# A change to a kernel

A Trainium2 kernel in raw Bass. Each change is traced through the code before it is run; then its result is given, and at the end why.

## The inputs

From the reference program:

~~~python
kernel_name = 'mk_gnn_ffn_d1_gnn_r32_a14cb3'
~~~

The reference program's inputs, by name, type and shape:

~~~text
x: float32 [3125, 256]
src: int32 [50000]
dst: int32 [50000]
edge_attr_194: float32 [50000, 194]
L0_gnn_Wq1: float32 [256, 256]
L0_gnn_bq1: float32 [256]
L0_gnn_Wk1: float32 [256, 256]
L0_gnn_bk1: float32 [256]
L0_gnn_Wv1: float32 [256, 256]
L0_gnn_bv1: float32 [256]
L0_gnn_We1: float32 [194, 256]
L0_gnn_Ws1: float32 [256, 256]
L0_gnn_bs1: float32 [256]
L0_gnn_Wq2: float32 [256, 256]
L0_gnn_bq2: float32 [256]
L0_gnn_Wk2: float32 [256, 256]
L0_gnn_bk2: float32 [256]
L0_gnn_Wv2: float32 [256, 256]
L0_gnn_bv2: float32 [256]
L0_gnn_We2: float32 [194, 256]
L0_gnn_Ws2: float32 [256, 256]
L0_gnn_bs2: float32 [256]
L0_ffn_Wg: float32 [256, 8]
L0_ffn_bg: float32 [8]
L0_ffn_W1: float32 [8, 256, 512]
L0_ffn_b1: float32 [8, 512]
L0_ffn_W2: float32 [8, 512, 256]
L0_ffn_b2: float32 [8, 256]
~~~

## The kernel

This version passes the check below. Parts that the changes do not touch are left out, as marked.

~~~python
from contextlib import ExitStack
import numpy as np
import concourse.bass as bass
from concourse import mybir
from concourse.alu_op_type import AluOpType as ALU
P = 128
N, D, H, C = 3125, 256, 4, 64
NB = -(-N // P)
NP = NB * P
E_REAL, ED = 50000, 194
T = 392
EDGES = T * P
WIN = P // 2
NW = -(-N // WIN)
LAST_NODE = NW * WIN - 1
S = T + NW - 1
# ... lines 17 to 21 left out
HW = C + 1
ROW = H * HW + H
MAXAT = H * HW
KAT, VAT = 8, 8 + D
SLOT = VAT + D
NULL = S * WIN
# ... lines 28 to 38 stand in the diff
AX = mybir.AxisListType
F32 = mybir.dt.float32
BF16 = mybir.dt.bfloat16
I32 = mybir.dt.int32
U32 = mybir.dt.uint32
ds = bass.ds
class Chain:
    def __init__(self, eng, sem, passed=None):
        self.eng, self.sem, self.passed, self.base, self.n = eng, sem, passed, 0, 0
    def after(self, ins, alone=False):
        ins.then_inc(self.sem, 1)
        self.n += 1
        if alone:
            wait_alone(self.eng, self.sem, self.base + self.n, self.passed)
        else:
            self.eng.wait_ge(self.sem, self.base + self.n)
# ... lines 55 to 57 left out
def kernel_program(nc, a):
    with ExitStack() as ctx:
        dram = lambda name, shape: nc.dram_tensor(name, shape, F32, kind="Internal").ap()
        tables = {"kv": dram("kv_table", (NP, 2 * D)), "skip": dram("skip_table", (NP, D)),
                  "part": dram("partials", (NULL + 1 + T, ROW))}
        scratch = lambda name, shape, dt: nc.dram_tensor(name, shape, dt, kind="Internal").ap()
        tables.update(local=scratch("local_dst", (S, P), BF16), flags=scratch("new_flags", (S, 2 * P), BF16),
                      slots=scratch("slot_rows", (2, S), I32))
        tables.update(z=dram("z_table", (NP + P, D)))
        keep = lambda name, shape, dt=F32: ctx.enter_context(nc.sbuf_tensor(name, shape, dt))
# ... lines 68 to 72 left out
        s_last = [ctx.enter_context(nc.semaphore(f"lastRows{i}")) for i in range(2)]
        s_later = [ctx.enter_context(nc.semaphore(f"laterBlocks{i}")) for i in range(2)]
        edges = ctx.enter_context(ExitStack())
        flags = lambda name, shape, dt=F32: edges.enter_context(nc.sbuf_tensor(name, shape, dt))
        k.update(q=flags("q", [P, 2 * NB, D]), dst_col=flags("dst_col", [P, S]),
                 last_col=flags("last_col", [P, S]), src_col=flags("src_col", [P, S], U32),
                 flags=flags("flags", [4 * G, HALVES, 2, P], BF16), slots=flags("slots", [1, 2, S], I32),
                 at_n=flags("at_n", [P, WIN]), own_n=flags("own_n", [P, 1]),
                 dlb=flags("dlb", [P, T], I32), dlc=flags("dlc", [CR, CH], I32), node=flags("node", [P, NB]),
                 cum=flags("cum", [P, NB + 1]), down=flags("down", [P, P]), wrap=flags("wrap", [P, P]))
# ... lines 83 to 86 left out
        with ExitStack() as ahead:
            early = lambda name, shape: ahead.enter_context(nc.sbuf_tensor(name, shape, F32))
            k.update(skip=early("skip1", [P, NB, D]), w2nd=early("w2nd", [P, 2, 4 * D]),
                     bias2nd=early("bias2nd", [P, 4 * D]))
            chain_pass(nc, a, tables, k, 1, s_last[0], k["skip"], s_later[0],
                       ((k["w2nd"], a["w2"].rearrange("(c p) n -> p c n", p=P)),
                        (k["bias2nd"], a["bias2"][None, :].to_broadcast([P, 4 * D]))), places=True)
            node_blocks(nc, a, tables, k, "middle", loads, s_later=s_later[0])
        edge_pass(nc, a, tables, k, 2, loads, s_last[1])
        edges.close()
        k.update(x1=keep("x1", [P, NB, D]), scratch=keep("scratch", [P, NB, D]),
                 w1=keep("w1", [P, XN, 2, XH]), w2=keep("w2", [P, XN, HC, D]), b1=keep("b1", [P, XN, XH]),
                 b2=keep("b2", [P, XN, D]))
        s_wx = ctx.enter_context(nc.semaphore("expertWeights"))
        weights = expert_weights(a, k)
# ... lines 102 to 107 stand in the diff
def expert_weights(a, k):
    w = []
    for e in range(XN):
        w.append((k["w1"][:, e], a["w1x"][e].rearrange("(c p) h -> p c h", p=P)))
        w.append((k["w2"][:, e], a["w2x"][e].rearrange("(c p) d -> p c d", p=P)))
    for e in range(XN):
        w.append((k["b1"][:, e], a["b1"][e:e + 1].to_broadcast([P, XH])))
        w.append((k["b2"][:, e], a["b2"][e:e + 1].to_broadcast([P, D])))
# ... lines 116 to 122 left out
    def sem(name):
        mine.append(nc.alloc_semaphore(prefix + name))
        return mine[-1]
    return sem
class EdgeLoads:
    def __init__(self, nc, a, tables, k, layer):
        self.nc, self.a, self.tables, self.k, self.layer = nc, a, tables, k, layer
        self.ctx = ExitStack()
    def __enter__(self):
        nm = f"e{self.layer}_"
        sb = lambda name, shape, dt=F32: self.ctx.enter_context(self.nc.sbuf_tensor(nm + name, shape, dt))
        sem = semaphores(self.nc, self.ctx, nm + "load_")
# ... lines 135 to 140 left out
        self.s_ft = [[sem(f"features{i}_{p}") for p in range(PAIRS)] for i in range(2)]
# ... lines 142 to 169 left out
def setup_and_first(nc, a, tables, k, loads):
    with ExitStack() as ctx:
        sb = lambda name, shape, dt=F32: ctx.enter_context(nc.sbuf_tensor("su_" + name, shape, dt))
        sem = lambda name: ctx.enter_context(nc.semaphore("su_" + name))
        node_i, node = sb("node_i", [P, NB], I32), k["node"]
        ends, ended = sb("ends", [P, T]), sb("ended", [P, 2, T])
        tile, idx = sb("tile", [P, NB]), sb("idx", [P, 2], U32)
        inside, upto = sb("inside", [P, 2, P], I32), sb("upto", [P, 2, P])
        part = sb("part", [P, NB])
        down, wrap, cum = k["down"], k["wrap"], k["cum"]
# ... lines 180 to 196 left out
        s_last, s_pool, s_v, s_ended, s_idx, s_counted, s_cum, s_null, s_nulled, s_ppassed = (
            sem(n) for n in ("lastLoaded", "pool", "vec", "ended", "idx", "counted", "cum", "null", "nulled", "ppassed"))
        s_slot, s_slots, s_slotrows, s_cut, s_spill, s_back, s_turnA, s_copied, s_turnB, s_source = (
            sem(n) for n in ("slot", "slots", "slotRows", "cut", "spilled", "reloaded", "turnA", "copied", "turnB",
# ... lines 201 to 206 left out
        def load_last(sp):
            sp.dma_start(dfb[:], a["dst_first"][None, :].to_broadcast([P, T])).then_inc(s_last, 16)
            sp.dma_start(dlb[:], a["dst_last"][None, :].to_broadcast([P, T])).then_inc(s_last, 16)
            for buffer, name in ((dlc, "dst_last_cols"), (dfc, "dst_first_cols"), (dbc, "dst_before_cols")):
                sp.dma_start(buffer[:], a[name]).then_inc(s_last, 16)
        def spill(sp):
            sp.wait_ge(s_slots, 1)
            by_row = lambda table: table.rearrange("(r c) x -> r c x", c=SC)
            sp.dma_start(tables["slots"][0].rearrange("(r c) -> r c", c=SC), t_u[:]).then_inc(s_spill, 16)
            sp.dma_start(tables["slots"][1].rearrange("(r c) -> r c", c=SC), w_i[:]).then_inc(s_spill, 16)
# ... lines 217 to 220 left out
            sp.dma_start(tables["part"][NULL:NULL + 1], null[:]).then_inc(s_nulled, 16)
        def reload(sp):
            sp.wait_ge(s_spill, 64)
            sp.dma_start(k["slots"][:], tables["slots"][None]).then_inc(s_back, 16)
# ... lines 225 to 233 left out
        def pool_work(pool):
            c = Chain(pool, s_pool)
            iota = lambda out, pattern, base, ch: c.after(nc.gpsimd.iota(
                out, pattern=pattern, base=base, channel_multiplier=ch, allow_small_or_imprecise_dtypes=True))
# ... lines 238 to 244 left out
            c.after(nc.gpsimd.affine_select(out=k["ident"][:], in_=k["ident"][:], compare_op=ALU.not_equal,
                                            fill=1.0, base=0, pattern=[[-1, P]], channel_multiplier=1))
# ... lines 247 to 254 left out
            c.after(nc.gpsimd.affine_select(out=k["tri"][:], in_=k["ones"][:], compare_op=ALU.is_ge, fill=0.0,
                                            base=0, pattern=[[1, P]], channel_multiplier=-1))
            c.after(nc.gpsimd.memset(down[:], 0.0))
            c.after(nc.gpsimd.affine_select(out=down[:], in_=down[:], compare_op=ALU.not_equal, fill=1.0,
                                            base=1, pattern=[[-1, P]], channel_multiplier=1))
            c.after(nc.gpsimd.memset(wrap[:], 0.0))
            c.after(nc.gpsimd.affine_select(out=wrap[:], in_=wrap[:], compare_op=ALU.not_equal, fill=1.0,
                                            base=-(P - 1), pattern=[[-1, P]], channel_multiplier=1))
            assert c.n == 14
        def pool_step(pool, j, s, use):
# ... lines 265 to 269 left out
            nc.gpsimd.indirect_dma_start(inside[:, s], None, a["dst"].rearrange("(t e) -> t e", e=P),
                                         bass.IndirectOffsetOnAxis(idx[:, s:s + 1], 0)).then_inc(s_rows[s], 16)
        def slot_rows(v, c):
            v.wait_ge(s_last, 80)
            c.after(nc.vector.tensor_single_scalar(dfb[:], dfb[:], 6, ALU.arith_shift_right))
            v.wait_ge(s_pool, 5)
# ... lines 276 to 288 left out
            nc.vector.tensor_scalar(base_w[:], wfs[:], float(WIN), None, ALU.mult).then_inc(s_slots, 1)
# ... lines 290 to 306 left out
        def vector_start(v):
# ... lines 308 to 317 left out
            v.wait_ge(s_pool, 6)
            c.after(nc.vector.tensor_tensor(k["chain_rows"][:, 0], dlc[:], tile64[:], ALU.add))
            c.after(nc.vector.tensor_tensor(k["chain_rows"][:, 1], dfc[:], tile64[:], ALU.add))
# ... lines 321 to 323 left out
        def count_inside(v, j, s, use):
            v.wait_ge(s_rows[s], use * 16)
            nc.vector.tensor_scalar(upto[:, s], inside[:, s], node[:, at(j)], 0.0, ALU.is_le, ALU.add,
                                    accum_out=part[:, at(j)]).then_inc(s_counted, 1)
# ... lines 328 to 346 left out
        def vector_end(v, c):
# ... lines 348 to 351 left out
            c.after(nc.vector.scalar_tensor_tensor(out=cum[:, 1:NB + 1], in0=tile[:], scalar=float(P), in1=part[:],
                                                   op0=ALU.mult, op1=ALU.add))
        def tensor_start(te):
            te.wait_ge(s_pool, 8)
# ... lines 356 to 370 left out
            "vector_start": vector_start, "vector_step": vector_step, "vector_turned": vector_turned,
            "vector_end": vector_end, "tensor_start": tensor_start, "tensor_turns": tensor_turns})
def each(eng, step, n=NB, ring=2, peel=1):
    for j in range(peel * ring + 1):
        step(j, j % ring, j // ring + 1)
    with eng.Fori(peel, (n - 1) // ring - 1) as it:
        for i in range(ring):
            step(it * ring + (1 + i), (1 + i) % ring, it + ((1 + i) // ring + 1))
    for j in range(n - ring, n):
        step(j, j % ring, j // ring + 1)
def later(j, ring=2):
    return not isinstance(j, int) or j >= ring
def block_of(ap, j):
    if isinstance(j, int):
        return ap[:, j]
    return ap[:, ds(j, 1)].rearrange("p o d -> p (o d)")
def blocks(table):
# ... lines 388 to 390 left out
def node_blocks(nc, a, tables, k, kind, loads, beside=None, s_later=None):
    gather, norm = kind == "middle", kind == "first"
    with ExitStack() as ctx:
        sb = lambda name, shape, dt=F32: ctx.enter_context(nc.sbuf_tensor(kind + "_" + name, shape, dt))
        sem = lambda name: ctx.enter_context(nc.semaphore(kind + "_" + name))
# ... lines 396 to 398 left out
        s_w, s_vec, s_z, s_turn, s_zT, s_mm, s_out = (
            sem(n) for n in ("weights", "vec", "z", "turned", "zT", "products", "outs"))
        s_in = [sem(f"in{i}") for i in range(2)]
        s_passed, s_ppassed = sem("passed"), sem("ppassed")
        if gather:
            skip, part = k["skip"], sb("part", [P, 2, ROW])
            den, joined = sb("den", [P, H]), sb("joined", [P, D])
            s_part = [sem(f"part{i}") for i in range(2)]
# ... lines 407 to 426 left out
        block = ctx.enter_context(nc.Block())
        @block.sync
        def _(sp):
            if norm:
                beside["load_last"](sp)
                sp.dma_start(xin[:, 0:3], blocks(a["x"])[:, 0:3]).then_inc(s_in[0], 16)
                sp.dma_start(w[:], a["w1"].rearrange("(c p) n -> p c n", p=P)).then_inc(s_w, 16)
                sp.dma_start(bias[:], a["bias1"][None, :].to_broadcast([P, 4 * D])).then_inc(s_w, 16)
                sp.dma_start(xin[:, 3:NB], blocks(a["x"])[:, 3:NB]).then_inc(s_in[1], 16)
            else:
                sp.dma_start(x_in[:, 0:8], blocks(a["x"])[:, 0:8]).then_inc(s_in[0], 16)
                sp.dma_start(x_in[:, 8:NB], blocks(a["x"])[:, 8:NB]).then_inc(s_in[1], 16)
# ... lines 439 to 463 left out
        def _(pool):
            if beside:
                beside["pool_work"](pool)
            def part_rows(j, s):
                if j >= 2:
                    pool.wait_ge(s_vec, (j - 1) * FRONT)
                nc.gpsimd.indirect_dma_start(part[:, s], None, tables["part"],
                                             bass.IndirectOffsetOnAxis(k["rows"][:, j:j + 1], 0)
                                             ).then_inc(s_part[s], 16)
            def add_x(j, s):
                if j == 0:
                    pool.wait_ge(s_in[0], 16)
                    pool.wait_ge(s_in[1], 16)
                pool.wait_ge(s_out, j + 1)
                own = outs[:, s, 3 * D:4 * D]
                nc.gpsimd.tensor_tensor(own, own, block_of(x_in, j), ALU.add).then_inc(s_skip, 1)
            if beside:
                each(pool, lambda j, s, use: beside["pool_step"](pool, j, s, use), peel=2)
            if gather:
                for j in range(NB + 4):
                    if j < NB:
                        part_rows(j, j % 2)
                    if j >= 4:
                        add_x(j - 4, j % 2)
        @block.vector
        def _(v):
            c = Chain(v, s_vec, s_passed)
            def begin(j, s, use):
                c.base, c.n = j * FRONT, 0
                if norm:
                    if isinstance(j, int) and j == 0:
                        v.wait_ge(s_in[0], 16)
# ... lines 496 to 525 left out
            def blocks_on(j, s, use):
# ... lines 527 to 532 left out
                if norm and isinstance(j, int) and j == 1:
                    v.wait_ge(s_w, 32)
                    v.wait_ge(s_in[1], 16)
# ... lines 536 to 547 left out
        def _(act):
            def step(j, s, use):
                if norm:
                    act.wait_ge(s_var, j + 1)
                    nc.scalar.activation(std[:], rs[:], ACT.Sqrt).then_inc(s_std, 1)
                act.wait_ge(s_turn, j + 1)
                turned = ps_turn[:, s, 0:D].rearrange("p (c n) -> p c n", c=2)
                if later(j):
                    act.wait_ge(s_mm, j - 1)
                nc.scalar.activation(zT[:, s], turned, ACT.Relu if kind == "middle" else ACT.Copy
                                     ).then_inc(s_zT, 1)
                if later(j, 3):
                    keep_q(j - 3, 1 - s)
            def keep_q(j, s):
                wait_alone(act, s_out, j + 1, s_apassed)
                for half in range(2):
                    own = rows_half(half)
                    cp = nc.scalar.copy(queries_of(j, half, own), outs[own, s, Q0:Q0 + D])
                cp.then_inc(s_q, 1)
            each(act, step, peel=2)
            for j in range(NB - 3, NB):
                keep_q(j, j % 2)
        @block.tensor
        def _(te):
# ... lines 572 to 608 left out
def edge_pass(nc, a, tables, k, layer, loads, s_last):
    with ExitStack() as ctx:
        nm = f"e{layer}_"
        sb = lambda name, shape, dt=F32: ctx.enter_context(nc.sbuf_tensor(nm + name, shape, dt))
        sem = semaphores(nc, ctx, nm)
# ... lines 614 to 631 left out
        s_g = [[sem(f"gathered{i}_{p}") for p in range(PAIRS)] for i in range(2)]
        s_st = [sem(f"stored{i}") for i in range(2)]
        block = ctx.enter_context(nc.Block())
# ... lines 635 to 662 left out
        def _(sp):
            def store(u, par, p):
                sp.wait_ge(s_res, u * PAIRS + (p + 1))
                lo = u * (G * WIN) + 2 * p * WIN
                rows = tables["part"][lo:lo + P] if isinstance(u, int) else tables["part"][ds(lo, P)]
                sp.dma_start(rows, res[:, par, p]).then_inc(s_st[par], 16)
            def stage(u, par, half2, has_a, has_c):
                if has_c:
                    sp.wait_ge(s_ee, u * PAIRS)
                if has_a and not is_last(u):
                    load_next(u, par)
                if has_c and not early(u, 2):
                    for p in range(PAIRS - 2, PAIRS):
                        store(u - 2, par, p)
                if has_c:
                    for p in range(PAIRS - 2):
                        store(u - 1, 1 - par, p)
            def load_next(u, par):
                loads.index(sp, u + 1, 1 - par)
                loads.rows_of_nodes(sp, u + 1, 1 - par)
                for p in range(PAIRS):
                    loads.features(sp, u + 1, 1 - par, p)
            stages(sp, stage)
            for p in range(PAIRS - 2, PAIRS):
                store(HALVES - 1, 1, p)
            for i in range(2):
                sp.wait_ge(s_st[i], 16 * PAIRS * (HALVES // 2))
        @block.gpsimd
        def _(pool):
            def stage(u, par, half2, has_a, has_c):
                if not has_a:
                    return
                wait_alone(pool, s_index[par], half2 * 16 + 16, s_ppassed)
                for p in range(PAIRS):
                    if not early(u, 2):
                        wait_alone(pool, s_sum, u * PAIRS + (p + 1 - 2 * PAIRS), s_ppassed)
                    for i in range(2):
                        g = i * PAIRS + p
                        nc.gpsimd.indirect_dma_start(work[:, par, i, p, KAT:SLOT], None, tables["kv"],
                                                     bass.IndirectOffsetOnAxis(si[:, par, g:g + 1], 0),
                                                     bounds_check=NP - 1, oob_is_err=False
                                                     ).then_inc(s_g[par][p], 16)
            def last_rows(c):
                until = min(HALVES - 1, (CR * (c + 1) - 1 + NW - 1) // G)
                for i in range(2):
                    wait_alone(pool, s_st[i], 16 * PAIRS * len(range(i, until + 1, 2)), s_ppassed)
                nc.gpsimd.indirect_dma_start(
# ... lines 710 to 716 stand in the diff
            te.wait_ge(s_w, 16)
            def features(u, par, half2, p):
                pair = u * PAIRS + p
                te.wait_ge(s_ft[par][p], half2 * 32 + 32)
                if not isinstance(u, int) or pair >= 2:
                    te.wait_ge(s_ee, pair - 1)
# ... lines 723 to 787 left out
        def _(act):
# ... lines 789 to 813 left out
            def stage(u, par, half2, has_a, has_c):
# ... lines 815 to 817 left out
                for p in range(PAIRS):
                    if has_a:
                        odd_ahead(u, p)
                    if has_c:
                        if p == 0:
                            act.wait_ge(s_mcol, u)
                            nc.scalar.activation(all_slots(1 - par)[:, :, C:MAXAT:HW], diff[:].rearrange("p h t -> p t h"),
                                                 ACT.Exp, scale=INV).then_inc(s_w8, 1)
# ... lines 826 to 835 left out
        def _(v):
# ... lines 837 to 843 left out
            def product(u, par, p):
# ... lines 845 to 849 left out
                nc.vector.tensor_tensor(prod[:, pair_slot(par, p)], work[:, par, :, p, KAT:VAT],
                                        ps_q[:, :, 0:D], ALU.mult).then_inc(s_prod, 1)
# ... lines 852 to 868 left out
            def maxima(u, par):
# ... lines 870 to 874 left out
                last = group(k["last_col"], u - 1)
                nc.vector.tensor_tensor(all_slots(1 - par)[:, :, MAXAT:ROW], col.rearrange("p h t -> p t h"),
                                        last.unsqueeze(2).to_broadcast([P, G, H]), ALU.mult).then_inc(s_mcol, 1)
            def windows(u, par):
                if not early(u, 2):
                    v.wait_ge(s_sum, u * PAIRS - PAIRS)
                nc.vector.tensor_tensor(seg[:, par], k["at_n"][:, None, :].to_broadcast([P, G, WIN]),
                                        group(k["dst_col"], u).unsqueeze(2).to_broadcast([P, G, WIN]),
                                        ALU.is_equal).then_inc(s_seg, 1)
# ... lines 884 to 924 left out
def chain_pass(nc, a, tables, k, layer, s_in, rows, s_later, ahead=(), places=False):
    with ExitStack() as ctx:
        nm = f"c{layer}_"
        sb = lambda name, shape, dt=F32: ctx.enter_context(nc.sbuf_tensor(nm + name, shape, dt))
        sem = lambda name: ctx.enter_context(nc.semaphore(nm + name))
        ps = lambda name, shape: ctx.enter_context(nc.psum_tensor(nm + name, shape, F32))
        last, first = k["last"], sb("first", [CR, CH, ROW])
# ... lines 932 to 936 left out
        ps_t, ps_in, ps_o = ps("ps_t", [P, 512]), ps("ps_in", [P, 3, 512]), ps("ps_o", [P, CH, 512])
        ps_top = [bank[0:CR, lo:lo + CH * H].rearrange("p (c h) -> p c h", c=CH) for bank, lo in ((ps_t, T), (ps_o[:, 1], 0))]
        GROUPS = ((0, 0, P), (1, P, 2 * P), (2, 2 * P, MAXAT))
        s_first, s_t, s_run, s_top, s_r, s_arg, s_weight, s_weighed, s_in_turn, s_sofar, s_o, s_side, s_share, s_vec, s_out, s_st = (
            sem(n) for n in ("first", "turned", "run", "top", "topBack", "arg", "weight", "weighed", "turnedIn",
                             "sofar", "sums", "side", "share", "vec", "out", "st"))
        s_ahead = sem("ahead")
        if places:
            node, cum, dlb = k["node"], k["cum"], k["dlb"]
# ... lines 946 to 949 left out
        block = ctx.enter_context(nc.Block())
        @block.sync
        def _(sp):
            sp.wait_ge(s_first, 16 * CH)
            for buffer, source in ahead:
                sp.dma_start(buffer[:], source).then_inc(s_ahead, 16)
            sp.dma_start(rows[:, 0:SOON], blocks(tables["skip"])[:, 0:SOON]).then_inc(s_ahead, 16)
            sp.wait_ge(s_out, 2)
            sp.dma_start(rows[:, SOON:NB], blocks(tables["skip"])[:, SOON:NB]).then_inc(s_later, 16)
            sp.wait_ge(s_st, 32)
# ... lines 960 to 965 stand in the diff
                    bass.IndirectOffsetOnAxis(k["chain_rows"][:, 1, c:c + 1].bitcast(U32), 0)).then_inc(s_first, 16)
        @block.tensor
        def _(te):
            if places:
                nc.tensor.matmul(before, k["down"][:], cum[:, 1:NB + 1], start=True, stop=False)
                nc.tensor.matmul(before, k["wrap"][:], cum[:, 0:NB], start=False, stop=True
                                 ).then_inc(s_prev, 1)
            te.wait_ge(s_in, 16 * CH)
            for c in range(CH):
                tr = nc.tensor.transpose(ps_t[0:H, c * CR:(c + 1) * CR], last[:, c, MAXAT:ROW],
# ... lines 976 to 978 left out
            for i in range(2):
                for c in range(CH):
# ... lines 981 to 983 left out
            for c in range(CH):
                te.wait_ge(s_weighed, c + 1)
                for g, lo, hi in GROUPS:
                    tr = nc.tensor.transpose(ps_in[0:hi - lo, g, c * CR:(c + 1) * CR], last[:, c, lo:hi],
# ... lines 988 to 1028 left out
        def _(v):
# ... lines 1030 to 1041 left out
            nc.vector.tensor_tensor(arg[:], last[:, :, MAXAT:ROW], ps_top[0], ALU.subtract).then_inc(s_arg, 1)
# ... lines 1043 to 1047 left out
            for q in range(CH):
                rows = by_head(last[:, q:q + 1, 0:MAXAT])
                nc.vector.tensor_tensor(rows, rows, of_head(weight[:, q:q + 1], 1), ALU.mult).then_inc(s_weighed, 1)
            v.wait_ge(s_r, 2)
            v.wait_ge(s_first, 16 * CH)
# ... lines 1053 to 1058 left out
            for g, lo, hi in GROUPS:
                v.wait_ge(s_in_turn, g + 1)
                nc.vector.tensor_tensor_scan(sofar[0:hi - lo, g, 1:T + 1], k["chain_same"][0:hi - lo],
                                             ps_in[0:hi - lo, g, 0:T], 0.0, ALU.mult, ALU.add).then_inc(s_sofar, 1)
# ... lines 1063 to 1072 left out
        def _(act):
            act.wait_ge(s_arg, 1)
            nc.scalar.activation(weight[:], arg[:], ACT.Exp, scale=INV).then_inc(s_weight, 1)
            act.wait_ge(s_side, 2)
            nc.scalar.activation(shares[:], sides[:], ACT.Exp, scale=INV).then_inc(s_share, 1)
            for q in range(0, CH, 2):
                act.wait_ge(s_out, q // 2 + 1)
                lo = NULL + 1 + q * CR
                nc.scalar.dma_start(tables["part"][lo:lo + 2 * CR].rearrange("(c r) w -> r c w", c=2), out[:, q:q + 2]
                                    ).then_inc(s_st, 16)
def last_blocks(nc, a, tables, k, s_later, weights, s_wx):
    RP, RZ = 6, 6
# ... lines 1085 to 1087 left out
    with ExitStack() as ctx:
        sb = lambda name, shape, dt=F32: ctx.enter_context(nc.sbuf_tensor("l_" + name, shape, dt))
        sem = lambda name: ctx.enter_context(nc.semaphore("l_" + name))
        x1, z = k["x1"], sb("z", [P, RZ, 2, D])
        part = sb("part", [P, RP, 2, ROW])
        den, joined = sb("den", [P, 2, H]), sb("joined", [P, 2, D])
        stats, mv, rs, nb = sb("stats", [P, 2, 6]), sb("mv", [P, NB, 2]), sb("rs", [P, NB]), sb("nb", [P, NB])
        zT, wg, bg, zero = sb("zT", [P, 2, 2, 2, P]), sb("wg", [P, 2, XN]), sb("bg", [P, XN]), sb("zero", [P, D])
        root = sb("root", [P, 1])
        ps_turn = ctx.enter_context(nc.psum_tensor("l_turn", [P, 2, 2, 2, P], F32))
        ps_sc = ctx.enter_context(nc.psum_tensor("l_scores", [P, 2, 512], F32))
        s_w, s_join, s_vec, s_x1, s_mv, s_var, s_std, s_nb, s_z, s_turn, s_zT, s_mm, s_score, s_zero, s_st = (
            sem(n) for n in ("weights", "joined", "vec", "x1", "mv", "var", "std", "nb", "z", "turned", "zT",
# ... lines 1101 to 1106 stand in the diff
        def pair_of(ap, p):
            return ap[:, 2 * p:2 * p + width(p)]
        def batch_of(b):
            return slice(2 * BATCH[b][0], min(2 * BATCH[b][1], NB))
        def batch_with(p):
            return [first <= p < end for first, end in BATCH].index(True)
        @block.sync
        def _(sp):
            sp.dma_start(wg[:], a["wg"].rearrange("(c p) n -> p c n", p=P)).then_inc(s_w, 16)
            sp.dma_start(bg[:], a["bg"][None, :].to_broadcast([P, XN])).then_inc(s_w, 16)
            sp.wait_ge(s_zero, 1)
            sp.dma_start(tables["z"][NP:NP + P], zero[:]).then_inc(s_st, 16)
            for p in range(NPAIR):
                rows = slice(2 * p * P, (2 * p + width(p)) * P)
                sp.wait_ge(s_x1, p + 1)
                if p == NPAIR - 1:
                    sp.dma_start(a["out"][rows.start:N], x1[0:N - rows.start, 2 * p]).then_inc(s_st, 16)
                else:
                    sp.dma_start(blocks(a["out"][rows]), pair_of(x1, p)).then_inc(s_st, 16)
                sp.wait_ge(s_z, p + 1)
                sp.dma_start(blocks(tables["z"][rows]), z[:, p % RZ, 0:width(p)]).then_inc(s_zst[p % RZ], 16)
                if p < len(weights):
                    sp.dma_start(*weights[p]).then_inc(s_wx, 16)
            sp.wait_ge(s_st, 16 * (1 + NPAIR))
            for r in range(RZ):
                sp.wait_ge(s_zst[r], 16 * len(range(r, NPAIR, RZ)))
        @block.gpsimd
        def _(pool):
            nc.gpsimd.memset(zero[:], 0.0).then_inc(s_zero, 1)
            for p in range(NPAIR):
                if p >= RP:
                    pool.wait_ge(s_join, p - RP + 1)
                for i in range(width(p)):
                    j = 2 * p + i
# ... lines 1141 to 1146 stand in the diff
            def join(p):
                w, ring = width(p), p % RP
                if 2 * p == SOON:
                    v.wait_ge(s_later, 16)
                v.wait_ge(s_part[ring], 16 * sum(width(o) for o in range(ring, p + 1, RP)))
                c.after(nc.vector.tensor_scalar(den[:, 0:w], part[:, ring, 0:w, C:MAXAT:HW], 1e-16, None, ALU.add))
                c.after(nc.vector.reciprocal(den[:, 0:w], den[:, 0:w]))
                sums = part[:, ring, 0:w, 0:MAXAT].rearrange("p b (h c) -> p b h c", h=H)[:, :, :, 0:C]
                nc.vector.tensor_tensor(joined[:, 0:w].rearrange("p b (h c) -> p b h c", h=H), sums,
                                        den[:, 0:w].unsqueeze(3).to_broadcast([P, w, H, C]), ALU.mult
# ... lines 1157 to 1171 left out
            def factors(b):
                v.wait_ge(s_std, b + 1)
                c.after(nc.vector.reciprocal(rs[:, batch_of(b)], rs[:, batch_of(b)]))
                nc.vector.scalar_tensor_tensor(out=nb[:, batch_of(b)], in0=mv[:, batch_of(b), 0], scalar=-1.0,
                                               in1=rs[:, batch_of(b)], op0=ALU.mult, op1=ALU.mult).then_inc(s_nb, 1)
            def score(p):
# ... lines 1178 to 1181 left out
                nc.vector.tensor_tensor(pair_of(k["scores"], p),
                                        ps_sc[:, s, 0:w * XN].rearrange("p (b n) -> p b n", n=XN),
                                        bg[:, None, :].to_broadcast([P, w, XN]), ALU.add).then_inc(s_score, 1)
# ... lines 1185 to 1201 left out
        def _(act):
# ... lines 1203 to 1205 left out
            def normed(p):
                ring = p % RZ
                act.wait_ge(s_nb, batch_with(p) + 1)
                if p >= RZ:
                    act.wait_ge(s_turn, p - RZ + 1)
                    act.wait_ge(s_zst[ring], 16 * (p // RZ))
# ... lines 1212 to 1238 left out
        def _(te):
            def turn(p):
                s, ring = p % 2, p % RZ
                te.wait_ge(s_z, p + 1)
                if p >= 2:
                    te.wait_ge(s_zT, p - 1)
                for i in range(width(p)):
                    for c in range(2):
                        tr = nc.tensor.transpose(ps_turn[:, s, i, c], z[:, ring, i, c * P:(c + 1) * P], k["ident"][:])
                tr.then_inc(s_turn, 1)
            def products(p):
                s = p % 2
                te.wait_ge(s_zT, p + 1)
                if p >= 2:
                    te.wait_ge(s_score, p - 1)
                for i in range(width(p)):
                    for c in range(2):
                        mm = nc.tensor.matmul(ps_sc[:, s, i * XN:(i + 1) * XN], zT[:, s, i, c], wg[:, c],
                                              start=(c == 0), stop=(c == 1))
                mm.then_inc(s_mm, 1)
            te.wait_ge(s_w, 32)
            turn(0)
            for p in range(NPAIR):
                if p + 1 < NPAIR:
                    turn(p + 1)
                products(p)
def route(nc, k, weights, s_wx):
    with ExitStack() as ctx:
        sb = lambda name, shape, dt=F32: ctx.enter_context(nc.sbuf_tensor("r_" + name, shape, dt))
        sem = lambda name: ctx.enter_context(nc.semaphore("r_" + name))
        ps_pre, ps_tot, ps_perm = (ctx.enter_context(nc.psum_tensor("r_ps" + n, [P, 512], F32))
                                   for n in ("pre", "tot", "perm"))
# ... lines 1271 to 1280 stand in the diff
        hot = k["x1"][:].bitcast(BF16).rearrange("p b (r n) -> p r b n", r=2)[:, :, :, 0:TX]
# ... lines 1282 to 1295 stand in the diff
            for buffer, source in weights:
# ... lines 1297 to 1320 stand in the diff
                c.after(tt(cand[:], score[:], over_b(best[:]), ALU.is_equal))
                c.after(nc.vector.scalar_tensor_tensor(
                    out=cand[:], in0=cand[:], scalar=-100.0, in1=at_e[:, None, :].to_broadcast([P, NB, XN]),
                    op0=ALU.mult, op1=ALU.add))
                c.after(nc.vector.tensor_reduce(low[:], cand[:], AX.X, ALU.min))
                c.after(tt(hit[:, r], cand[:], over_b(low[:]), ALU.is_equal))
                if r == 0:
# ... lines 1328 to 1334 stand in the diff
            flat = lambda t: t[:].rearrange("p e b -> p (e b)")
            c.after(nc.vector.tensor_copy(tot[:], from_ps(ps_tot)))
            c.after(nc.vector.tensor_tensor_scan(flat(upto), flat(keep), flat(tot), 0.0, ALU.mult, ALU.add))
            c.after(ts(tiles[:], upto[:, :, NB - 1], float(P - 1), None, ALU.add))
            c.after(nc.vector.tensor_copy(tiles_i[:], tiles[:]))
            c.after(nc.vector.tensor_single_scalar(tiles_i[:], tiles_i[:], 7, ALU.arith_shift_right))
            c.after(nc.vector.tensor_copy(tiles[:], tiles_i[:]))
            c.after(nc.vector.tensor_tensor_scan(ends[:], tiles[:], zero[:], 0.0, ALU.add, ALU.add))
            c.after(tt(begin[:], ends[:], tiles[:], ALU.subtract))
            c.after(ts(begin[:], begin[:], float(P), -1.0, ALU.mult, ALU.add))
            c.after(tt(place[:], upto[:], tot[:], ALU.subtract))
            c.after(tt(place[:], place[:], begin[:].unsqueeze(2).to_broadcast([P, XN, NB]), ALU.add))
            c.after(tt(place[:], place[:], from_ps(ps_pre), ALU.add))
            c.after(tt(place[:], place[:], by_e(goes[:]), ALU.mult))
            c.after(nc.vector.tensor_reduce(slots[:, 1], place[:].rearrange("p e b -> p b e"), AX.X, ALU.max))
# ... lines 1350 to 1369 stand in the diff
            c.after(nc.vector.tensor_copy(k["expert"][:], expert[:]))
            v.wait_ge(s_perm, 1)
            c.after(nc.vector.tensor_copy(perm[:], ps_perm[:, 0:TX]))
            c.after(tt(both[:], perm[:], ps_perm[:, TX:2 * TX], ALU.add))
            c.after(ts(none[:], both[:], 0.0, pad[:, 0:1], ALU.is_equal, ALU.mult))
            c.after(nc.vector.scalar_tensor_tensor(out=perm[:], in0=both[:], scalar=-1.0, in1=none[:],
                                                   op0=ALU.add, op1=ALU.add))
            c.after(nc.vector.tensor_copy(k["perm"][:], perm[:]))
        @block.tensor
        def _(te):
            te.wait_ge(s_goes, 1)
            goes_f = goes[:].rearrange("p b e -> p (b e)")
# ... lines 1382 to 1388 stand in the diff
            mm.then_inc(s_perm, 1)
def experts(nc, a, tables, k, s_wx):
    with ExitStack() as ctx:
        sb = lambda name, shape, dt=F32: ctx.enter_context(nc.sbuf_tensor("x_" + name, shape, dt))
        sem = lambda name: ctx.enter_context(nc.semaphore("x_" + name))
# ... lines 1394 to 1396 left out
        rows = sb("rows", [P, LONG], U32)
# ... lines 1398 to 1404 left out
        block = ctx.enter_context(nc.Block())
        def has_second_next(j):
            return not isinstance(j, int) or j + 2 < TX
# ... lines 1408 to 1413 left out
        def _(pool):
# ... lines 1415 to 1444 left out
        def _(te):
# ... lines 1446 to 1490 left out
            te.wait_ge(s_wx, 16 * 4 * XN)
# ... lines 1492 to 1496 left out
        def _(act):
            def copy_z(j, s):
                act.wait_ge(s_tz, j + 1)
                if later(j):
                    act.wait_ge(s_h, j - 1)
                nc.scalar.copy(zT[:, s], ps_z[:, s, 0:D].rearrange("p (c n) -> p c n", c=2)).then_inc(s_zT, 1)
            def step(j, s, use):
                act.wait_ge(s_th, j + 1)
                if later(j):
                    act.wait_ge(s_mm, j - 1)
                nc.scalar.activation(hid[:, s], ps_t[:, s, 0:XH], ACT.Gelu).then_inc(s_hid, 1)
                if has_second_next(j):
                    copy_z(j + 2, s)
            copy_z(0, 0)
            copy_z(1, 1)
            each(act, step, TX)
        @block.vector
        def _(v):
            def results(j, slot):
                e = expert_of(v, j)
                v.wait_ge(s_mm, j + 1)
                if later(j, RING):
                    v.wait_ge(s_add, j * 16 - 16 * (RING - 1))
                nc.vector.tensor_tensor(y[:, slot], ps_y[:, slot % 2, 0:D],
                                        k["b2"][:, ds(e, 1)].rearrange("p o d -> p (o d)"), ALU.add).then_inc(s_y, 1)
            def step(j, slot, use):
                s = slot % 2
                e = expert_of(v, j)
                v.wait_ge(s_h, j + 1)
                if later(j):
                    v.wait_ge(s_th, j - 1)
                nc.vector.tensor_tensor(pre[:, s], ps_h[:, s, 0:XH], k["b1"][:, ds(e, 1)].rearrange("p o h -> p (o h)"),
                                        ALU.add).then_inc(s_pre, 1)
                if has_previous(j):
                    results(j - 1, (slot - 1) % RING)
            v.wait_ge(s_wx, 16 * 4 * XN)
            each(v, step, TX, RING)
            results(TX - 1, (TX - 1) % RING)
        @block.sync
        def _(sp):
            sp.wait_ge(s_add, 16 * TX)
# ... lines 1538 to 1571 left out
~~~

## The check

Each version is built for the chip and then run in the instruction-level simulator with its race detector on. The run must end, and the outputs must be finite and agree with the reference within bounds. A version can fail by a data race, a semaphore race, a deadlock, NaN or inf, wrong values, a read of memory that it has not written, or a refusal by the build. The simulator fills memory that was never written with NaN and refuses most reads of bytes that still belong to an earlier tile. The race detector takes semaphore waits and drains, with what follows from them, as order. Queue order serves between TensorE's matmuls and transposes, except in the row-tile case below; on another engine it does not order a compute instruction's write after an earlier compute instruction's read, whatever the distance. It also counts as data races, when nothing orders them, two engines on one PSUM bank and 32-partition quadrant, reads included; two matmuls from different row tiles of one tiling mode into one bank and quadrant; and two Pool instructions in which different Q7 cores both read or both write the same 16 partitions, the cores being counted from each operand's start partition. A wait on an engine's compute instruction covers its earlier compute instructions. Most reads of SBUF or PSUM bytes last written under another tensor's name are refused, padding included.

## Change 1, to the kernel above

~~~diff
--- before.py
+++ after.py
@@ -28,11 +28,12 @@
 CH, CR = 4, T // 4
 XN, XH = 8, 512
 HC = XH // P
-TX = (2 * NP + XN * (P - 1)) // P
+TX = (2 * N + XN * (P - 1)) // P
 HUGE = 3e38
 WEIGHTS_EARLY = 5
 SOON = 8
 LOW = -1e30
+BIG = 65536.0
 INV = 1.0 / 8.0
 EPS = 1e-5
 ACT = mybir.ActivationFunctionType
@@ -102,6 +103,12 @@
         chain_pass(nc, a, tables, k, 2, s_last[1], k["x1"], s_later[1])
         k.update(scores=keep("scores", [P, NB, XN]),
                  perm=keep("perm", [P, TX], U32), expert=keep("expert", [1, TX], I32))
+        route_keep = lambda name, shape, dt=F32: keep("r_" + name, shape, dt)
+        k.update(at_e=route_keep("at_e", [P, XN]), at_t=route_keep("at_t", [P, TX], BF16),
+                 at_p=route_keep("at_p", [P, P], BF16), node_lo=route_keep("node_lo", [P, 1]),
+                 node_hi=route_keep("node_hi", [P, NB], BF16), pad=route_keep("pad", [P, 1]),
+                 keep=route_keep("keep", [P, XN, NB]), zero8=route_keep("zero8", [P, XN]),
+                 real=route_keep("real", [P, 1]), beyond=route_keep("beyond", [P, 1]))
         last_blocks(nc, a, tables, k, s_later[1], weights[0:2 * WEIGHTS_EARLY], s_wx)
         route(nc, k, weights[2 * WEIGHTS_EARLY:], s_wx)
         experts(nc, a, tables, k, s_wx)
@@ -710,7 +717,7 @@
                     k["last"][:, c], None, tables["part"][0:(until + 1) * G * WIN],
                     bass.IndirectOffsetOnAxis(k["chain_rows"][:, 0, c:c + 1].bitcast(U32), 0)).then_inc(s_last, 16)
             stages(pool, stage)
-            for c in range(CH):
+            for c in range(CH - 1):
                 last_rows(c)
         @block.tensor
         def _(te):
@@ -960,6 +967,9 @@
             sp.wait_ge(s_ahead, 16 * (1 + len(ahead)))
         @block.gpsimd
         def _(pool):
+            nc.gpsimd.indirect_dma_start(
+                last[:, CH - 1], None, tables["part"][0:NULL],
+                bass.IndirectOffsetOnAxis(k["chain_rows"][:, 0, CH - 1:CH].bitcast(U32), 0)).then_inc(s_in, 16)
             for c in range(CH):
                 nc.gpsimd.indirect_dma_start(
                     first[:, c], None, tables["part"][0:NULL],
@@ -1101,6 +1111,7 @@
                              "products", "score", "zero", "stored"))
         s_part = [sem(f"part{i}") for i in range(RP)]
         s_zst = [sem(f"zStored{i}") for i in range(RZ)]
+        s_masks = sem("masks")
         block = ctx.enter_context(nc.Block())
         def width(p):
             return 1 if p == NPAIR - 1 else 2
@@ -1141,6 +1152,25 @@
                     nc.gpsimd.indirect_dma_start(part[:, p % RP, i], None, tables["part"],
                                                  bass.IndirectOffsetOnAxis(k["rows"][:, j:j + 1], 0)
                                                  ).then_inc(s_part[p % RP], 16)
+            iota = lambda out, pattern, base, ch: nc.gpsimd.iota(
+                out, pattern=pattern, base=base, channel_multiplier=ch, allow_small_or_imprecise_dtypes=True)
+            iota(k["at_e"][:], [[1, XN]], 0, 0)
+            iota(k["at_t"][:], [[1, TX]], 0, 0)
+            iota(k["at_p"][:], [[1, P]], 0, 0)
+            iota(k["node_lo"][:], [[1, 1]], 1, 1)
+            iota(k["node_hi"][:], [[P, NB]], 0, 0)
+            iota(k["pad"][:], [[1, 1]], NP + 1, 1)
+            nc.gpsimd.memset(k["keep"][:, :, 1:NB], 1.0)
+            nc.gpsimd.memset(k["keep"][:, :, 0:1], 0.0)
+            nc.gpsimd.memset(k["zero8"][:], 0.0)
+            nc.gpsimd.memset(k["real"][:], 1.0).then_inc(s_masks, 1)
+            nc.gpsimd.memset(k["beyond"][:], BIG).then_inc(s_masks, 1)
+            pool.wait_ge(s_masks, 2)
+            inside = N - (NB - 1) * P
+            nc.gpsimd.affine_select(out=k["real"][:], in_=k["real"][:], compare_op=ALU.is_ge, fill=0.0,
+                                    base=inside - 1, pattern=[[0, 1]], channel_multiplier=-1)
+            nc.gpsimd.affine_select(out=k["beyond"][:], in_=k["beyond"][:], compare_op=ALU.is_ge, fill=0.0,
+                                    base=-inside, pattern=[[0, 1]], channel_multiplier=1)
         @block.vector
         def _(v):
             c = Chain(v, s_vec)
@@ -1271,10 +1301,11 @@
         best, cand, low = sb("best", [P, NB]), sb("cand", [P, NB, XN]), sb("low", [P, NB])
         hit, rest = sb("hit", [P, 2, NB, XN]), sb("rest", [P, NB, XN])
         goes = sb("goes", [P, NB, XN])
-        keep, tot = sb("keep", [P, XN, NB]), sb("tot", [P, XN, NB])
+        keep, tot = k["keep"], sb("tot", [P, XN, NB])
         upto, place = sb("upto", [P, XN, NB]), sb("place", [P, XN, NB])
         tiles_i = sb("tiles_i", [P, XN], I32)
-        tiles, ends, begin, zero = (sb(n, [P, XN]) for n in ("tiles", "ends", "begin", "zero"))
+        tiles, ends, begin = (sb(n, [P, XN]) for n in ("tiles", "ends", "begin"))
+        zero = k["zero8"]
         slots, slots_i = sb("slots", [P, 2, NB]), sb("slots_i", [P, 2, NB], I32)
         lo_i, hi_i = sb("lo_i", [P, 2, NB], I32), sb("hi_i", [P, 2, NB], I32)
         lo, hi = sb("lo", [P, 2, NB], BF16), sb("hi", [P, 2, NB], BF16)
@@ -1282,14 +1313,13 @@
         halves = k["scratch"][:].bitcast(BF16)
         hot_lo = halves[:, :, 0:2 * P].rearrange("p b (r n) -> p r b n", r=2)
         hot_hi = halves[:, :, 2 * P:2 * P + 4 * TX].rearrange("p b (r n) -> p r b n", r=2)
-        at_e, at_t, at_p = sb("at_e", [P, XN]), sb("at_t", [P, TX], BF16), sb("at_p", [P, P], BF16)
-        node_lo, node_hi, pad = sb("node_lo", [P, 1]), sb("node_hi", [P, NB], BF16), sb("pad", [P, 1])
+        at_e, at_t, at_p = k["at_e"], k["at_t"], k["at_p"]
+        node_lo, node_hi, pad = k["node_lo"], k["node_hi"], k["pad"]
         both = sb("both", [P, TX])
         after, expert = sb("after", [1, TX, XN - 1]), sb("expert", [1, TX])
         none, perm = sb("none", [P, TX]), sb("permf", [P, TX])
-        s_pool, s_v, s_goes, s_cum, s_hot, s_perm = (
-            sem(n) for n in ("pool", "vec", "goes", "cum", "hot", "perm"))
-        BIG = 65536.0
+        s_v, s_goes, s_cum, s_beyond, s_found, s_hot, s_low, s_high, s_perm = (
+            sem(n) for n in ("vec", "goes", "cum", "beyond", "found", "hot", "low", "high", "perm"))
         block = ctx.enter_context(nc.Block())
         @block.sync
         def _(sp):
@@ -1297,24 +1327,22 @@
                 sp.dma_start(buffer, source).then_inc(s_wx, 16)
         @block.gpsimd
         def _(pool):
-            iota = lambda out, pattern, base, ch: nc.gpsimd.iota(
-                out, pattern=pattern, base=base, channel_multiplier=ch,
-                allow_small_or_imprecise_dtypes=True).then_inc(s_pool, 1)
-            iota(at_e[:], [[1, XN]], 0, 0)
-            iota(at_t[:], [[1, TX]], 0, 0)
-            iota(at_p[:], [[1, P]], 0, 0)
-            iota(node_lo[:], [[1, 1]], 1, 1)
-            iota(node_hi[:], [[P, NB]], 0, 0)
-            iota(pad[:], [[1, 1]], NP + 1, 1)
-            nc.gpsimd.memset(keep[:, :, 1:NB], 1.0).then_inc(s_pool, 1)
-            nc.gpsimd.memset(keep[:, :, 0:1], 0.0).then_inc(s_pool, 1)
-            nc.gpsimd.memset(zero[:], 0.0).then_inc(s_pool, 1)
+            for r in range(2):
+                pool.wait_ge(s_found, r + 1)
+                nc.gpsimd.tensor_tensor(hot_hi[:, r, :, TX:2 * TX], hot[:, r],
+                                        node_hi[:].unsqueeze(2).to_broadcast([P, NB, TX]), ALU.mult
+                                        ).then_inc(s_high, 1)
+        @block.scalar
+        def _(act):
+            for r in range(2):
+                act.wait_ge(s_found, r + 1)
+                nc.scalar.activation(hot_hi[:, r, :, 0:TX], hot[:, r], ACT.Copy, scale=node_lo[:, 0:1]
+                                     ).then_inc(s_low, 1)
         @block.vector
         def _(v):
             c = Chain(v, s_v)
             tt, ts = nc.vector.tensor_tensor, nc.vector.tensor_scalar
             over_b = lambda ap: ap.unsqueeze(2).to_broadcast([P, NB, XN])
-            v.wait_ge(s_pool, 9)
             score = k["scores"]
             for r in range(2):
                 c.after(nc.vector.tensor_reduce(best[:], score[:], AX.X, ALU.max))
@@ -1328,7 +1356,10 @@
                     c.after(nc.vector.scalar_tensor_tensor(out=rest[:], in0=hit[:, 0], scalar=-HUGE, in1=score[:],
                                                            op0=ALU.mult, op1=ALU.add))
                     score = rest
-            tt(goes[:], hit[:, 0], hit[:, 1], ALU.add).then_inc(s_goes, 1)
+            c.after(tt(goes[:], hit[:, 0], hit[:, 1], ALU.add))
+            nc.vector.tensor_scalar(goes[:, NB - 1], goes[:, NB - 1], k["real"][:, 0:1], None, ALU.mult
+                                    ).then_inc(s_goes, 1)
+            v.wait_ge(s_goes, 1)
             v.wait_ge(s_cum, 2)
             by_e = lambda ap: ap.rearrange("p b e -> p e b")
             from_ps = lambda ps: by_e(ps[:, 0:NB * XN].rearrange("p (b e) -> p b e", e=XN))
@@ -1350,20 +1381,20 @@
             c.after(nc.vector.scalar_tensor_tensor(out=place[:], in0=by_e(goes[:]), scalar=-BIG, in1=place[:],
                                                    op0=ALU.mult, op1=ALU.add))
             c.after(nc.vector.tensor_reduce(slots[:, 0], place[:].rearrange("p e b -> p b e"), AX.X, ALU.min))
-            c.after(ts(slots[:, 0], slots[:, 0], BIG, None, ALU.add))
+            ts(slots[:, 0], slots[:, 0], BIG, None, ALU.add).then_inc(s_beyond, 1)
+            ts(slots[:, 1, NB - 1:NB], slots[:, 1, NB - 1:NB], k["beyond"][:, 0:1], None, ALU.add).then_inc(s_beyond, 1)
+            v.wait_ge(s_beyond, 2)
             c.after(nc.vector.tensor_copy(slots_i[:], slots[:]))
             c.after(nc.vector.tensor_single_scalar(lo_i[:], slots_i[:], P - 1, ALU.bitwise_and))
             c.after(nc.vector.tensor_single_scalar(hi_i[:], slots_i[:], 7, ALU.arith_shift_right))
             c.after(nc.vector.tensor_copy(lo[:], lo_i[:]))
             c.after(nc.vector.tensor_copy(hi[:], hi_i[:]))
             for r in range(2):
+                tt(hot[:, r], hi[:, r].unsqueeze(2).to_broadcast([P, NB, TX]),
+                   at_t[:, None, :].to_broadcast([P, NB, TX]), ALU.is_equal).then_inc(s_found, 1)
+            for r in range(2):
                 tt(hot_lo[:, r], lo[:, r].unsqueeze(2).to_broadcast([P, NB, P]),
                    at_p[:, None, :].to_broadcast([P, NB, P]), ALU.is_equal).then_inc(s_hot, 1)
-                c.after(tt(hot[:, r], hi[:, r].unsqueeze(2).to_broadcast([P, NB, TX]),
-                           at_t[:, None, :].to_broadcast([P, NB, TX]), ALU.is_equal))
-                ts(hot_hi[:, r, :, 0:TX], hot[:, r], node_lo[:, 0:1], None, ALU.mult).then_inc(s_hot, 1)
-                tt(hot_hi[:, r, :, TX:2 * TX], hot[:, r], node_hi[:].unsqueeze(2).to_broadcast([P, NB, TX]),
-                   ALU.mult).then_inc(s_hot, 1)
             c.after(tt(after[:], at_t[0:1].unsqueeze(2).to_broadcast([1, TX, XN - 1]),
                        ends[0:1, None, 0:XN - 1].to_broadcast([1, TX, XN - 1]), ALU.is_ge))
             c.after(nc.vector.tensor_reduce(expert[:], after[:], AX.X, ALU.add))
@@ -1382,7 +1413,9 @@
             nc.tensor.matmul(ps_pre[:, 0:NB * XN], k["tri"][:], goes_f, start=True, stop=True).then_inc(s_cum, 1)
             nc.tensor.matmul(ps_tot[:, 0:NB * XN], k["ones"][:], goes_f, start=True, stop=True).then_inc(s_cum, 1)
             for r in range(2):
-                te.wait_ge(s_hot, 3 * r + 3)
+                te.wait_ge(s_hot, r + 1)
+                te.wait_ge(s_low, r + 1)
+                te.wait_ge(s_high, r + 1)
                 for b in range(NB):
                     mm = nc.tensor.matmul(ps_perm[:, 0:2 * TX], hot_lo[:, r, b], hot_hi[:, r, b],
                                           start=(r == 0 and b == 0), stop=(r == 1 and b == NB - 1))
~~~

### Trace

1. The diff in order.
   - `TX` goes from `(2*NP + XN*(P-1))//P` to `(2*N + ...)//P`; `BIG` becomes global.
   - Ten `r_` SBUF tensors are allocated in `kernel_program`.
   - `last_rows` runs `CH - 1` times in the edge pass, and the last load moves to the Pool of `chain_pass`, on `s_in`.
   - `last_blocks` gains `s_masks`, six iotas, five memsets and two `affine_select`s.
   - `route` takes those tensors from `k` and drops `s_pool`; it gains `s_beyond`, `s_found`, `s_low` and `s_high`.
   - `goes` and `slots` are masked for the last block.
   - The two `hot_hi` products move to ScalarE and Pool, and TensorE waits on three semaphores.

2. Value of `TX`. N = 3125, NB = 25, NP = 3200. Before: (6400 + 1016)//128 = 7416//128 = 57. After: (6250 + 1016)//128 = 7266//128 = 56. Are 56 tiles enough? Eight experts with 6250 routed rows in all need at most floor((6250 + 8·127)/128) = 56 tiles, provided the 75 padded nodes are not routed. Capacity holds if the mask works.

3. The mask. `inside` = 3125 − 24·128 = 53. `real` keeps 1.0 where 52 − p >= 0, so p = 0..52. `beyond` keeps BIG where p − 53 >= 0. Both memsets increment `s_masks`, and `pool.wait_ge(s_masks, 2)` stands before the in-place selects, so both values are ordered. In `route`, `goes` is written and waited for by `c.after`, then block 24 is multiplied by `real` with the increment of `s_goes`. TensorE and VectorE both wait for 1. For a padded node slot 0 becomes 0 + 65536, and slot 1 becomes 0 + 65536 through `beyond`. Then `hi` = 512, exact in bf16 and never equal to 0..55, so the node leaves no mark in `perm`. The two `slots` writes touch different columns and `s_beyond` reaches 2 before the copy. The mask is right.

4. The moved load of `last`. Does `te.wait_ge(s_in, 16 * CH)` still get its count? The edge pass gives 3·16 = 48 and the new DMA 16, making 64. Are the rows it reads stored? The edge pass's sync stream ends with waits on both `s_st`, and the load is in the next block. It writes `last[:, 3]`, which the other loads do not touch. The source slice ends at NULL = 440·64 = 28160, as for `first`. The later store to `part` starts at NULL + 1, so it is disjoint. Nothing is lost here.

5. Tensors carried across blocks. `at_e`, `at_t`, `at_p`, `node_lo`, `node_hi`, `pad`, `keep` and `zero8` are written whole on Pool in `last_blocks` and read in `route` under the same names. The two `keep` memsets cover columns 1..24 and 0. The order rests on the end of the Block, whose code is not printed; the moved load depends on it too. Their size is about 1.3 KiB per partition, and much of it leaves `route`.

6. The split products. VectorE writes `hot[:, 0]`, `hot[:, 1]` and increments `s_found` to 1 and 2. ScalarE and Pool wait for r + 1 and write columns 0:56 and 56:112 of each r part, which do not overlap. `halves` uses 256 + 4·56 = 480 of 512 bf16 columns. Pool reads and writes SBUF only. ScalarE's scale is a `[P, 1]` SBUF operand, which the Trainium skill's page on ScalarE allows. The products (up to 128, and multiples of 128 up to 3072) are exact in bf16. TensorE waits for `s_hot`, `s_low` and `s_high` at r + 1. No engine in this block waits in a circle: VectorE waits for `s_perm` only after its last `s_hot` increment.

7. Other users of `TX`. `ps_perm[:, 0:2*TX]` is 112 columns, inside one bank. `experts` calls `each(act, step, TX)` and `each(v, step, TX, RING)`. Does `each` visit every j when n is 56?
   - The head is `range(peel*ring + 1)`, so 0, 1, 2 with ring 2.
   - The loop is `Fori(1, (n - 1)//ring - 1)`.
   - The tail is `range(n - ring, n)`.
   
   Check with NB = 25: the bound is 12 − 1 = 11, it = 1..10, so j = 3..22, and the tail is 23, 24. Complete, so the end is exclusive. Old TX = 57: the bound is 27, it = 1..26, j = 3..54, and the tail is 55, 56. Complete.
   New TX = 56: 55//2 = 27, the bound is 26, it = 1..25, j = 3..52, and the tail is 54, 55. Step 53 is never issued.

8. VectorE with `RING`. Its value is in lines left out; 57 worked, so it should divide 56, for instance 2 or 4. With 4: the head is 0..4, the bound is 55//4 − 1 = 12, it = 1..11, j = 5..48, and the tail is 52..55. Steps 49, 50 and 51 are missing. Any ring above 1 that divides 56 leaves a hole, because 55 is then no multiple of it.

9. What the hole does to the counts. ScalarE's `step` increments `s_hid` once per visited j, so it can reach at most 55, never 56. VectorE's step increments `s_pre` once and then expects absolute counts: `v.wait_ge(s_h, j + 1)`. `results(j - 1, ...)` waits `s_mm` at j and increments `s_y` once, so skipped steps also skip results. `s_y` stays below 56 even after the final `results(55, ...)`. The scatter side must reach `sp.wait_ge(s_add, 16 * TX)` = 896, one increment of 16 per tile, which is 56 completed tiles. Could another engine fill the gap? TensorE's lines are left out. If it uses `each` too, it lacks an item and the absolute waits for 55 and 56 cannot be met. If it visits all 56, it lacks ScalarE's and VectorE's outputs for the skipped tiles. Both cases stall.

10. Does another failure come sooner? Up to the hole each step has its old ring slot and waits, and `route` computes a correct permutation. The stall is in the tail of `experts`, after every output-producing step before it has run in order. A wrong-value outcome would need the run to end, which the unreachable 896 forbids.

11. Weighing. The masks, the moved gather and the split products all close; the reliance on the Block end is the only soft point. The even `TX` is certain on every schedule: `each` needs n − 1 to be a multiple of the ring, and 56 breaks that. The forecast is a hang in the expert block, with waits on counts that never arrive.

Verdict before the run: it deadlocks (chance of passing: 4 in 100).

### Result

The version deadlocked.

~~~text
DeadlockException: Deadlock detected!
simulate(): machine quiescent with 5 timeline(s) still parked — deadlock:
  Core 0: PL waits for PE, PE waits for PL.
  The program has branches, so an instruction said to be still to come may never run.
  Core 0: PL is stuck at I-11527 (EventSemaphore, just before kernel.py:1453): x_turnedZ (Sem236) is 45 and must be >= 49. PE I-12045 (Matmult, kernel.py:1485) adds 1 on each pass of its loop, and PE is stuck in that loop at I-12207; 5 more instructions would add to it.
  Core 0: PE is stuck at I-12207 (EventSemaphore, just before kernel.py:1485): x_gathered1 (Sem247) is 176 and must be >= 192. PL I-11543 (DMACopy, kernel.py:1453) would add 16, but comes 9 instructions after I-11527, where PL is stuck.
  Core 0: SP is stuck at I-13205 (UnconditionalBranch): x_added (Sem244) is 640 and must be >= 896. PL I-11537 (DMACopy, kernel.py:1460) would add 16, but comes 6 instructions after I-11527, where PL is stuck; 8 more instructions would add to it.
  Core 0: DVE is stuck at I-13004 (EventSemaphore, just before kernel.py:1561): x_h (Sem238) is 44 and must be >= 45. PE I-11986 (Matmult, kernel.py:1494) adds 1 on each pass of its loop, and PE is stuck in that loop at I-12207; 7 more instructions would add to it.
  Core 0: ACT is stuck at I-12656 (EventSemaphore, just before kernel.py:1535): x_turnedZ (Sem236) is 45 and must be >= 46. PE I-12045 (Matmult, kernel.py:1485) adds 1 on each pass of its loop, and PE is stuck in that loop at I-12207; 5 more instructions would add to it.
~~~

## Trying a fix

Steps 7 and 8 found the hole. With `TX` at 56, `each` skips steps, likely on Pool too: its `x_turnedZ` wait for 49 precedes the gather bringing `x_gathered1` from 176 to 192, which PE needs before raising `x_turnedZ` above 45. SP's 896 then stays unreachable from 640.

~~~diff
--- before.py
+++ after.py
@@ -384,5 +384,5 @@
         for i in range(ring):
             step(it * ring + (1 + i), (1 + i) % ring, it + ((1 + i) // ring + 1))
-    for j in range(n - ring, n):
+    for j in range(((n - 1) // ring - 1) * ring + 1, n):
         step(j, j % ring, j // ring + 1)
 def later(j, ring=2):
~~~

The tail now starts right after the last looped step: 53 with ring 2, 49 with ring 4, 41 with ring 8. Every `j` below 56 is issued once, in order. For `n` = 25 with ring 2 the start stays 23, so the node blocks are unchanged. The new risk is left-out expert code that handles look-ahead or final waits by a fixed tail length, or a wrong value in `route` that the stall hid; the traced masks and guards make both unlikely. Chance of passing: 88 in 100.

The patched version passed the check.

The run confirms that the patched version passes in the simulator with the masks, the moved gather and the split products kept; it was not run on a chip. The patch cures the fault: it issues the skipped steps, adds no wait beyond those steps' own and gives up no part of the change. The longer tail is unrolled code. The Pool skip and the ring of 8 in the try were inferred from the message's counts, since Pool's lines are left out.

## Why change 1 failed

The rule comes from the code of `each`: its loop ends at `(n - 1) // ring - 1`, and the tail `range(n - ring, n)` joins on only when the ring divides n - 1. At n = 57, and at 25 with ring 2, it does, which protected the earlier kernel. The emitted program lacks the work it waits for, so a chip would hang too (not run).

The trace in hindsight. The forecast of a deadlock was right. Step 7 decided it by running `each` at n = 56 and finding "Step 53 is never issued"; step 8 generalised it correctly to any ring above 1 that divides 56.

Step 10 is false in "The stall is in the tail of `experts`, after every output-producing step before it has run in order". Only Pool likely reached its tail. PE is stuck inside its loop, DVE waits for tile 44's product, and only 640/16 = 40 tiles were added.

Steps 8 and 9 rested on left-out lines for `RING` and TensorE; Pool's likely skip of gathers, which closes the cycle, was not traced. The pass of the patched version settles, in the simulator, the doubt of steps 5 and 11 about the end of the Block.

To carry over. When a change alters a trip count passed to a helper that peels a head and tail around a hardware loop, list the indices at the joins for every ring size used. Here the old tail was complete only when the ring divided n - 1.
